# A change to a kernel

A Trainium2 kernel in raw Bass. Each change is traced through the code before it is run; then its result is given, and at the end why.

## The inputs

From the reference program:

~~~python
kernel_name = 'mk_adaln_ffn_d1_seqx_r4_f74301'
_drawn_inputs = setup_inputs
def setup_inputs(seed: int=0):
    np.random.seed(seed)
    _w = jnp.asarray
    def _rec_inputs():
        import jax
        import jax.numpy as jnp
        _rk = jax.random.key(seed)
        x = -1.394e-06 + 0.9999 * jax.random.normal(jax.random.fold_in(_rk, 1), (16, 256, 512), jnp.float32)
        _lenS = 256 - jax.random.randint(jax.random.fold_in(_rk, 7), (16,), 0, max(1, 256 // 4) + 1, jnp.int32)
        _lenS2 = 256 - jax.random.randint(jax.random.fold_in(_rk, 8), (16,), 0, max(1, 256 // 4) + 1, jnp.int32)
        cond_2048 = -0.00499425 + 1.0058 * jax.random.normal(jax.random.fold_in(_rk, 11), (16, 512), jnp.float32)
        return (x, cond_2048)
    x, cond_2048 = _rec_inputs()
    def _L0_cond_setup():
        import jax, jax.numpy as jnp
        import numpy as np
        B, T, D = (16, 128, 512)
        key = jax.random.key(seed)
        k0, k1, k2, k3 = jax.random.split(key, 4)
        scale = 1.0 / np.sqrt(D)
        return {'initial_state': jax.random.normal(k0, (B, D), jnp.float32), 'inputs': jax.random.normal(k1, (B, T, D), jnp.float32), 'W_ih': jax.random.normal(k2, (D, 3 * D), jnp.float32) * scale, 'W_hh': jax.random.normal(k3, (D, 3 * D), jnp.float32) * scale, 'b_ih': jnp.zeros((3 * D,), jnp.float32), 'b_hh': jnp.zeros((3 * D,), jnp.float32)}
    _L0_cond_all = _L0_cond_setup()
    _L0_cond_in = {k: v for k, v in _L0_cond_all.items() if k in ('W_ih', 'W_hh', 'b_ih', 'b_hh')}
    del _L0_cond_all
    def _L0_ffn_setup():
        import jax, jax.numpy as jnp
        import numpy as np
        IN_F, OUT_F = (512, 512)
        N_EXPERTS, RANK, TOP_K = (8, 128, 2)
        key = jax.random.key(seed)
        k_x, k_r, k_a, k_b = jax.random.split(key, 4)
        hidden_states = jax.random.normal(k_x, (4, 1024, IN_F), dtype=jnp.float32)
        router_w = jax.random.normal(k_r, (IN_F, N_EXPERTS), dtype=jnp.float32) * IN_F ** (-0.5)
        Wa = jax.random.normal(k_a, (N_EXPERTS, IN_F, RANK), dtype=jnp.float32) * IN_F ** (-0.5)
        Wb = jax.random.normal(k_b, (N_EXPERTS, RANK, OUT_F), dtype=jnp.float32) * RANK ** (-0.5)
        return {'hidden_states': hidden_states, 'router_w': router_w, 'Wa': Wa, 'Wb': Wb}
    _L0_ffn_all = _L0_ffn_setup()
    _L0_ffn_in = {k: v for k, v in _L0_ffn_all.items() if k in ('router_w', 'Wa', 'Wb')}
    del _L0_ffn_all
    return {'x': x, 'cond_2048': cond_2048, 'L0_cond_W_ih': _L0_cond_in['W_ih'], 'L0_cond_W_hh': _L0_cond_in['W_hh'], 'L0_cond_b_ih': _L0_cond_in['b_ih'], 'L0_cond_b_hh': _L0_cond_in['b_hh'], 'L0_ffn_router_w': _L0_ffn_in['router_w'], 'L0_ffn_Wa': _L0_ffn_in['Wa'], 'L0_ffn_Wb': _L0_ffn_in['Wb']}
def setup_inputs(seed=0):
    import zlib
    import numpy as np
    out = dict(_drawn_inputs(seed))
    spreads = {'L0_cond_b_ih': (0.0, 0.1), 'L0_cond_b_hh': (0.0, 0.1)}
    factors = {}
    for name, (base, spread) in spreads.items():
        noise = np.random.default_rng([zlib.crc32(name.encode()), seed]).standard_normal(out[name].shape)
        drawn = base * np.exp(spread * noise) if base else spread * noise
        out[name] = jnp.asarray(drawn.astype(out[name].dtype))
    for name, factor in factors.items():
        out[name] = (out[name] * factor).astype(out[name].dtype)
    return out
~~~

## The kernel

This version passes the check below. Parts that the changes do not touch are left out, as marked.

~~~python
from contextlib import ExitStack
import concourse.bass as bass
from concourse import mybir
F32 = mybir.dt.float32
F16 = mybir.dt.float16
BF16 = mybir.dt.bfloat16
U32 = mybir.dt.uint32
ALU = mybir.AluOpType
ACT = mybir.ActivationFunctionType
P = 128
PART_SCALE = 128.0
PROD_SCALE = PART_SCALE * PART_SCALE
TERMS = ((0, 0), (0, 1), (1, 0))
NORM_FLOOR = 1e-12
HN, RG, ZG = 0, 1, 2
def wait(eng, sem, value):
    if value > 0:
        eng.wait_ge(sem, value)
def gru_moe_kernel(nc, x, cond, W_ih, W_hh, b_ih, b_hh, router_w, Wa, Wb, out):
    B, T, D = x.shape
    NE, _, R = Wa.shape
# ... lines 22 to 28 stand in the diff
    assert B * 2 == 32 and R == P and D == K * P and K == 4 and NE == S == 8
    x_blocks = x.rearrange("b (n t) d -> n t b d", t=S)
    out_blocks = out.rearrange("b (n t) d -> n t b d", t=S)
    with ExitStack() as ctx:
        def sb(name, shape, dt=F32):
            return ctx.enter_context(nc.sbuf_tensor(name, shape, dt))
        def ps(name, shape):
            return ctx.enter_context(nc.psum_tensor(name, shape, F32))
        def sem(name):
            return ctx.enter_context(nc.semaphore(name))
        whh32 = sb("whh32", [P, K, 3, K, P])
        wih32 = sb("wih32", [P, K, 3, D])
        ih_place = wih32[:, :, :, :].rearrange("p k g n -> p (k g n)")
        hh_place = whh32[:, :, :, :, :].rearrange("p k g j c -> p (k g j c)")
        wb32 = ih_place[:, 0:NE * D].rearrange("p (e n) -> p e n", e=NE)
        wa32 = [place[:, n0:n0 + 2 * NE * R].rearrange("p (k e r) -> p k e r", k=2, e=NE)[:, k, :, :]
# ... lines 45 to 62 stand in the diff
        expert_no = sb("expert_no", [P, NE])
        col_less_row = sb("col_less_row", [P, P])
        ident = sb("ident", [P, P])
        XIN, XS = 5, 3
        cond_sb = sb("cond_sb", [P, P])
        cond_t = sb("cond_t", [P, K, 32])
        xin = sb("xin", [P, XIN, D])
# ... lines 70 to 76 stand in the diff
        hist = sb("hist", [P, HB, K, S, B])
        tr = sb("tr", [P, 3 * K, 32])
        pre = sb("pre", [P, 3, K, B])
        rr = sb("rr", [P, K * B])
        zz = sb("zz", [P, K, B])
        omz = sb("omz", [P, K * B])
        rhn = sb("rhn", [P, K, B])
        npre = sb("npre", [P, K, B])
# ... lines 85 to 87 left out
        hf = sb("hf", [P, 2, K, P], F16)
# ... lines 89 to 104 left out
        y = sb("y", [P, YB, 2, P], F16)
        acc = sb("acc", [P, D])
        outb = sb("outb", [P, D])
        gates = ps("gates", [P, 4 * P])
        zbank = ps("zbank", [P, 4 * P])
        pairs = [ps(f"pairs{i}", [P, 4 * P]) for i in range(2)]
# ... lines 111 to 122 stand in the diff
            return ybanks[m % 2]
        def o_at(m):
            return (nbank, obank)[m % 2] if m < LEFT else last_o[(m - LEFT) % len(last_o)]
# ... lines 126 to 133 stand in the diff
        whh_loaded = [sem(f"whh{k}_loaded") for k in range(K)]
        wih_loaded = [sem(f"wih{k}_loaded") for k in range(K)]
        wa_loaded = [[sem(f"wa{half}{k}_loaded") for k in range(K)] for half in range(2)]
        wb_loaded = [sem(f"wb{e}_loaded") for e in range(NE)]
# ... lines 138 to 141 left out
        first_loaded = [sem(f"first{b}_loaded") for b in range(FIRST)]
# ... lines 143 to 148 left out
        xlo_ready = sem("xlo_ready")
        x_turned = [sem(f"x{i}_turned") for i in range(2)]
# ... lines 151 to 158 stand in the diff
        rh_turned = sem("rh_turned")
        r_summed = sem("r_summed")
        hn_summed = sem("hn_summed")
        z_turned = sem("z_turned")
# ... lines 163 to 171 left out
        both_parts_ready = sem("both_parts_ready")
        hf_ready = sem("hf_ready")
        sq_ready = sem("sq_ready")
        sq_step = sem("sq_step")
        logits_done = sem("logits_done")
# ... lines 177 to 184 left out
        y_done = sem("y_done")
        yhi_ready = sem("yhi_ready")
        y32_ready = sem("y32_ready")
        ylo_ready = sem("ylo_ready")
        o_done = sem("o_done")
        acc_done = sem("acc_done")
# ... lines 191 to 194 left out
        def upper_half(part):
            return sqs[:, part, :].bitcast(BF16).rearrange("p (c h) -> p c h", h=2)[:, :, 1]
# ... lines 197 to 210 stand in the diff
                parts = [whh[:, p, k, :, col * P:(col + 1) * P] for p in range(2)]
                SPLITS.append((whh_loaded[k], 16, src, parts[0], [(src, parts[0], parts[1])]))
        for k in range(K):
            split_ih(k)
        N_IH_SPLITS = len(SPLITS)
# ... lines 216 to 220 left out
        def split_wa(half):
            for k in range(K):
                src = wa32[k][:, half_of(half), :]
                parts = [wa[:, p, k, half_of(half), :] for p in range(2)]
                SPLITS.append((wa_loaded[half][k], 16, src, parts[0], [(src, parts[0], parts[1])]))
        def split_wb(e):
            src = wb32[:, e, :]
# ... lines 228 to 246 left out
        def _(sp):
# ... lines 248 to 253 left out
            def turn_x(b, part, half):
                ks = slice(half * K // 2, (half + 1) * K // 2)
# ... lines 256 to 264 left out
            def load_late(i):
                if i < 2 * K:
                    half, k = i // K, i % K
                    if i == K // 2:
                        sp.wait_ge(weights_split, splits_before(N_GRU_SPLITS))
                    sp.dma_start(wa32[k][:, half_of(half), :], Wa[half_of(half)].rearrange("e (p k) r -> k p e r", k=K)[k]
                                 ).then_inc(wa_loaded[half][k], 16)
                else:
                    e = i - 2 * K
                    sp.dma_start(wb32[:, e, :], Wb[e]).then_inc(wb_loaded[e], 16)
            def beside(n):
                i, s = n // S, n % S
                sp.wait_ge(h_ready, n + 1)
                if LEAD + n < 2 * K + NE:
# ... lines 279 to 281 left out
                if 1 <= i and i + 2 < NB:
                    b = i + 2
# ... lines 284 to 290 stand in the diff
                    if s == 4:
                        sp.wait_ge(xlo_begun, b + 1 - FIRST)
                        turn_x(b, 1, 0)
                    if s == 7:
                        sp.wait_ge(xlo_ready, b + 1)
                        turn_x(b, 1, 1)
                if 1 <= i and i + 3 < NB and s in (2, 3):
                    load_x(i + 3, s - 2)
                if 2 <= i and s in (5, 6):
                    store(i - 2, s - 5)
            sp.wait_ge(consts_ready, 2)
# ... lines 302 to 311 stand in the diff
            for b in (1, 2):
                sp.wait_ge(whh_loaded[b], 16)
                load_first(b)
            sp.wait_ge(weights_split, splits_before(N_IH_SPLITS))
# ... lines 316 to 321 left out
            sp.wait_ge(acc_done, T)
            sp.dma_start(out_blocks[NB - 1, :, :, 0:D // 2], outb[:, 0:D // 2]).then_inc(out_sent, 16)
            sp.wait_ge(out_sent, 32 * (NB - 1) + 16)
            sp.wait_ge(last_half_sent, 16)
        @block.gpsimd
        def _(pool):
            nc.gpsimd.memset(cond_sb[:, :], 0.0).then_inc(consts_ready, 1)
            nc.gpsimd.memset(bias_h[:, :, :], 0.0)
            nc.gpsimd.memset(bias_i[:, :, :], 0.0).then_inc(consts_ready, 1)
# ... lines 331 to 350 left out
            def split_x(b, half, n):
                of = slice(half * D // 2, (half + 1) * D // 2)
                pool.wait_ge(xhi_ready, b + 1)
                pool.wait_ge(x_scaled, b - 2)
# ... lines 355 to 368 stand in the diff
                wait(pool, logits_done, f)
# ... lines 370 to 375 stand in the diff
                pool.wait_ge(yhi_ready, m + 1)
                pool.wait_ge(y32_ready, m + 1)
                wait(pool, o_done, m - YB + 1)
                nc.gpsimd.tensor_tensor(y[:, m % YB, 1, :], y32[:, m % 2, :], y[:, m % YB, 0, :], ALU.subtract
                                        ).then_inc(ylo_ready, 1)
            def invert_norm(f):
# ... lines 382 to 386 left out
                wait(pool, wt_ready, f)
                nc.gpsimd.tensor_tensor(rnorm[:, :], normf[:, :], root_pow[:, :], ALU.pow).then_inc(rnorm_step, 1)
            def gaps(f):
                pool.wait_ge(top_step, f * TOP_STEPS + 1)
                wait(pool, wt_ready, f)
# ... lines 392 to 396 left out
                wait(pool, comb_ready, f)
                for t in range(2):
                    nc.gpsimd.tensor_scalar(pick[:, t, :], expert_no[:, :], top_no[:, t:t + 1], 1 / PROD_SCALE,
                                            ALU.is_equal, ALU.mult).then_inc(pick_ready, 1)
            def combine(f):
                pool.wait_ge(pick_ready, 2 * (f + 1))
                pool.wait_ge(wt_ready, f + 1)
                wait(pool, comb_ready, f)
                nc.gpsimd.tensor_scalar(second[:, :], pick[:, 1, :], wt[:, 1:2], None, ALU.mult
                                        ).then_inc(second_ready, 1)
            def prepare_state():
                pool.wait_ge(cond_turned, 1)
                nc.gpsimd.tensor_scalar(hist[:, past(-1), :, S - 1, :], cond_t[:, :, 0:B], PART_SCALE, None, ALU.mult
                                        ).then_inc(h_ready, 1)
# ... lines 411 to 440 stand in the diff
                for part in range(2):
                    less_upper_half(NB - 1, part)
                for m in range(LAST, T):
                    low_y(m)
                    if m == LAST + 1:
                        invert_norm(NB - 1)
# ... lines 447 to 453 left out
        def _(act):
            for k in range(K):
                if k == 2:
                    act.dma_start(xin[:, 0, :], x_blocks[0]).then_inc(first_loaded[0], 16)
                act.dma_start(wih32[:, k, :, :].rearrange("p g n -> p (g n)"), W_ih[k * P:(k + 1) * P, :]
                              ).then_inc(wih_loaded[k], 16)
            def split_weights(n):
                loaded, count, src, hi, _ = SPLITS[n]
# ... lines 462 to 467 left out
            def split_x(b):
                act.wait_ge(xin_loaded[b % 2], 32 * ((b - FIRST) // 2 + 1))
                wait(act, x_turned[b % 2], 64 * ((b - FIRST) // 2))
                nc.scalar.activation(xh[:, b % 2, 0, :], xin[:, b % XIN, :], ACT.Copy, scale=PART_SCALE
                                     ).then_inc(xhi_ready, 1)
            def scale_x(b):
                wait(act, xlo_ready, b)
                nc.scalar.activation(x128[:, :], xin[:, b % XIN, :], ACT.Copy, scale=PART_SCALE).then_inc(x_scaled, 1)
            def seed(n):
                q = n % 2
                act.wait_ge(pair_done, n // 2 + 1)
                wait(act, rh_turned, n)
                nc.scalar.activation(gates[:, 0:2 * P], pairs[n // 2 % 2][:, 0:2 * P], ACT.Copy,
                                     scale=step_rows[:, q:q + 1]).then_inc(seeded, 1)
            def seed_z(n):
# ... lines 483 to 502 stand in the diff
                                     ).then_inc(both_parts_ready, 1)
            def gru_step(n):
                act.wait_ge(r_summed, n + 1)
                nc.scalar.activation(rr[:, :], pre[:, RG, :, :].rearrange("p k b -> p (k b)"), ACT.Sigmoid,
                                     scale=1 / PROD_SCALE).then_inc(r_ready, 1)
# ... lines 508 to 511 left out
                nc.scalar.activation(zz[:, :, :].rearrange("p k b -> p (k b)"), zpre, ACT.Sigmoid,
                                     scale=1 / PROD_SCALE).then_inc(z_ready, 1)
                nc.scalar.activation(omz[:, :], zpre, ACT.Sigmoid, scale=-1 / PROD_SCALE)
                act.wait_ge(npre_ready, n + 1)
                nc.scalar.activation(nn[:, :], npre[:, :, :].rearrange("p k b -> p (k b)"), ACT.Tanh,
                                     scale=1 / PROD_SCALE).then_inc(n_ready, 1)
# ... lines 518 to 520 left out
            def square(f):
                wait(act, sq_step, (f - 1) * SQ_STEPS + 1)
                act.wait_ge(h_ready, (f + 1) * S + 1)
                nc.scalar.activation(sq[:, :], hist[:, f % HB, :, :, :].rearrange("p k s b -> p (k s b)"), ACT.Square
                                     ).then_inc(sq_ready, 1)
            def gather_states(f, part):
                act.wait_ge(both_parts_ready, 2 * ((f + 1) * S + 1))
                wait(act, logits_done, f)
                nc.scalar.activation(hf[:, part, :, :].rearrange("p k (s b) -> p (k s) b", b=B),
                                     hparts[:, f % HB, :, :, part * B:(part + 1) * B].rearrange(
                                         "p k s b -> p (k s) b"), ACT.Copy).then_inc(hf_ready, 1)
            def read_router(f):
                act.wait_ge(logits_done, f + 1)
                wait(act, top_step, f * TOP_STEPS)
                wait(act, rnorm_step, f * RN_STEPS)
                nc.scalar.activation(router[:, :], router_bank(f)[:, P:P + NE + 1], ACT.Copy).then_inc(router_read, 1)
            def weigh(f):
                act.wait_ge(rnorm_step, (f + 1) * RN_STEPS)
                act.wait_ge(gap_ready, 3 * f + 2)
                wait(act, comb_ready, f)
                nc.scalar.activation(wt[:, :], gap[:, :], ACT.Sigmoid, scale=rnorm[:, :]).then_inc(wt_ready, 1)
            def split_y(m):
                act.wait_ge(y_done, m + 1)
                wait(act, o_done, m - YB + 1)
                nc.scalar.activation(y[:, m % YB, 0, :], y_at(m)[:, 0:P], ACT.Copy, scale=1 / PART_SCALE
                                     ).then_inc(yhi_ready, 1)
                wait(act, ylo_ready, m - 1)
# ... lines 548 to 564 stand in the diff
                    scale_x(i + 2)
                if n == 0:
                    split_first(2)
# ... lines 568 to 574 stand in the diff
                    split_y(m)
                    if m == LAST + 1:
                        read_router(NB - 1)
                    if m == LAST + 2:
                        weigh(NB - 1)
                act.wait_ge(last_half_done, 1)
                act.dma_start(out_blocks[NB - 1, :, :, D // 2:D], outb[:, D // 2:D]).then_inc(last_half_sent, 16)
            act.wait_ge(consts_ready, 4)
            nc.scalar.activation(table_use[:, :], ones[:, :], ACT.Sigmoid)
            for n in range(N_GRU_SPLITS):
# ... lines 585 to 587 left out
                if n == N_IH_SPLITS:
                    keep_biases()
# ... lines 590 to 602 stand in the diff
                copy_high(n)
                beside(n)
            last_experts()
        @block.vector
        def _(dve):
            def split_first(b):
                hi, lo = [xs[:, b, part, :, :].rearrange("p k t -> p (k t)") for part in range(2)]
                dve.wait_ge(xhi_ready, b + 1)
                nc.vector.scalar_tensor_tensor(out=lo, in0=first_banks[b][:, :], scalar=PART_SCALE, in1=hi,
                                               op0=ALU.mult, op1=ALU.subtract).then_inc(xlo_ready, 1)
# ... lines 613 to 628 left out
            def gru_step(n):
# ... lines 630 to 633 left out
                nc.vector.tensor_tensor(pre[:, RG, :, :], tr[:, RG * K:(RG + 1) * K, 0:B],
                                        tr[:, RG * K:(RG + 1) * K, B:2 * B], ALU.add).then_inc(r_summed, 1)
# ... lines 636 to 638 left out
                nc.vector.tensor_tensor(pre[:, HN, :, :], tr[:, HN * K:(HN + 1) * K, 0:B],
                                        tr[:, HN * K:(HN + 1) * K, B:2 * B], ALU.add).then_inc(hn_summed, 1)
                dve.wait_ge(z_turned, n + 1)
                nc.vector.tensor_tensor(pre[:, ZG, :, :], tr[:, 2 * K:3 * K, 0:B], tr[:, 2 * K:3 * K, B:2 * B],
                                        ALU.add).then_inc(z_summed, 1)
                dve.wait_ge(hn_summed, n + 1)
# ... lines 645 to 654 stand in the diff
                dve.wait_ge(n_ready, n + 1)
                nc.vector.scalar_tensor_tensor(out=u[:, :], in0=nn[:, :], scalar=PART_SCALE, in1=omz[:, :],
                                               op0=ALU.mult, op1=ALU.mult).then_inc(u_ready, 1)
                dve.wait_ge(u_ready, n + 1)
                uu = u[:, :].rearrange("p (k b) -> p k b", b=B)
# ... lines 660 to 665 stand in the diff
                nc.vector.max(top[:, :], router[:, 0:NE]).then_inc(top_step, 1)
                dve.wait_ge(top_step, f * TOP_STEPS + 1)
                nc.vector.max_index(top_at[:, :], top[:, :], router[:, 0:NE]).then_inc(top_step, 1)
            def add_expert(m):
                f, e = m // NE, m % NE
                dve.wait_ge(o_done, m + 1)
                if e == NE - 1:
                    wait(dve, out_sent, 32 * f)
                wait(dve, acc_done, m)
                if e == 0:
                    dve.wait_ge(second_ready, f + 1)
                    nc.vector.scalar_tensor_tensor(out=comb[:, :], in0=pick[:, 0, :], scalar=wt[:, 0:1],
                                                   in1=second[:, :], op0=ALU.mult, op1=ALU.add).then_inc(comb_ready, 1)
                    dve.wait_ge(comb_ready, f + 1)
                if m == T - 1:
                    for n0 in (0, D // 2):
                        of = slice(n0, n0 + D // 2)
                        nc.vector.scalar_tensor_tensor(out=outb[:, of], in0=o_at(m)[:, of], scalar=comb[:, e:e + 1],
                                                       in1=acc[:, of], op0=ALU.mult, op1=ALU.add
                                                       ).then_inc(last_half_done if n0 else acc_done, 1)
                    return
                nc.vector.scalar_tensor_tensor(out=(outb if e == NE - 1 else acc)[:, :], in0=o_at(m)[:, :],
                                               scalar=comb[:, e:e + 1],
                                               in1=(xin[:, f % XIN, :] if e == 0 else acc[:, :]),
# ... lines 690 to 695 stand in the diff
                    rank_experts(i - 1)
                if n < FIRST - 1:
                    split_first(n + 1)
                if 0 <= n - 1 < len(SPLITS) - N_GRU_SPLITS:
# ... lines 700 to 705 left out
            for n in range(N_GRU_SPLITS):
                split_weights(n)
                if n == 8:
                    split_first(0)
                if n == 8:
# ... lines 711 to 716 stand in the diff
            last_experts()
        @block.tensor
        def _(pe):
# ... lines 720 to 725 left out
            def product(held, out, lhsT, rhs, start, stop, cols=P, col0=0):
                if held:
                    return matmul_held(out, lhsT, rhs, cols, col0, start, stop)
                return nc.tensor.matmul(out, lhsT, rhs, start=start, stop=stop, skip_group_check=True)
            def turned(b, k, part):
# ... lines 731 to 738 stand in the diff
                mm.then_inc(first_turned, 1)
            def wait_turned(b):
                if b < FIRST:
# ... lines 742 to 792 stand in the diff
                pe.wait_ge(z_seeded, 1)
                pe.wait_ge(both_parts_ready, 2)
                sides = ((gates, slice(0, 2 * P), rh_done), (zbank, slice(2 * P, 3 * P), z_done))
                for pw in range(2):
                    for k in range(K):
# ... lines 798 to 801 left out
                        for bank, cols, done in sides:
                            for j in range(K):
                                mm = nc.tensor.matmul(bank[32 * j:32 * j + 32, 0:cols.stop - cols.start],
                                                      (st if pw else prior)[:, k, :], whh[:, pw, k, j, cols],
                                                      start=False, stop=(pw == 1 and k == K - 1), skip_group_check=True)
                            if pw == 1 and k == K - 1:
                                mm.then_inc(done, 1)
            def state_part(n):
# ... lines 810 to 816 left out
                pe.wait_ge(both_parts_ready, 2 * (n + 1))
                for k in range(K):
                    for j in range(K):
                        mm = nc.tensor.matmul(gates[32 * j:32 * j + 32, 0:2 * P], prior[:, k, :],
                                              whh[:, 0, k, j, 0:2 * P], start=False, stop=(k == K - 1),
                                              skip_group_check=True)
                mm.then_inc(rh_done, 1)
                pe.wait_ge(z_seeded, n + 1)
                for k in range(K):
                    for pw in range(2):
                        for j in range(K):
                            mm = product(pw == 1, zbank[32 * j:32 * j + 32, 0:P], prior[:, k, :],
                                         whh[:, pw, k, j, 2 * P:3 * P], False, pw == 1 and k == K - 1, 2 * B, 32 * j)
                mm.then_inc(z_done, 1)
            def route(f):
                bank = router_bank(f)
                if f == 0:
                    pe.wait_ge(weights_split, splits_before(N_RW_SPLITS))
# ... lines 835 to 842 stand in the diff
                    nc.tensor.matmul(bank[:, P + NE:P + NE + 1], upper_half(part), ones_bf[:, :],
                                     start=(part == 0), stop=(part == 2), skip_group_check=True)
                pe.wait_ge(hf_ready, 2 * (f + 1))
                n = 0
                for k in range(K):
                    for ph, pw in TERMS:
                        mm = product((ph, pw) == (0, 1), bank[:, P:P + NE], hf[:, ph, k, :], rw[:, pw, k, :], n == 0,
# ... lines 850 to 870 stand in the diff
                if m - LEFT in FROM_PAIRS:
                    pe.wait_ge(seeded, T)
                    pe.wait_ge(z_seeded, T)
                elif m - LEFT == FROM_OBANK:
                    pe.wait_ge(acc_done, LEFT)
                elif m - LEFT == FROM_GATES:
                    pe.wait_ge(rh_turned, T)
                elif m - LEFT == FROM_ZBANK:
                    pe.wait_ge(z_turned, T)
                elif m > LEFT:
                    pe.wait_ge(acc_done, m - len(last_o) + 1)
                else:
                    wait(pe, acc_done, m - 1)
            def expert_up(m):
                pe.wait_ge(ylo_ready, m + 1)
                wait_sum_bank(m)
                for n, (ph, pw) in enumerate(TERMS):
# ... lines 888 to 899 stand in the diff
                    for g in range(4):
                        rows = slice(32 * g, 32 * g + 32)
# ... lines 902 to 926 stand in the diff
                expert_up(LEFT)
                expert_up(LEFT + 1)
                for m in range(LAST, T):
                    expert_down(m)
# ... lines 931 to 937 left out
            for g, n_cols in ((gates, 2), (zbank, 1)):
                for c in range(n_cols):
                    mm = nc.tensor.matmul(g[:, c * P:(c + 1) * P], zeros, zeros, start=(c == 0), stop=(c == n_cols - 1),
                                          skip_group_check=True)
                mm.then_inc(primed, 1)
            pe.wait_ge(ident_step, 2)
            turn_first(0)
            put_first_biases()
# ... lines 946 to 958 stand in the diff
            last_experts()
_INS = ['x', 'cond_2048', 'L0_cond_W_ih', 'L0_cond_W_hh', 'L0_cond_b_ih', 'L0_cond_b_hh', 'L0_ffn_router_w',
        'L0_ffn_Wa', 'L0_ffn_Wb']
def kernel(**inputs):
# ... lines 963 to 967 left out
    for name in _INS:
        a = np.ascontiguousarray(inputs[name])
        arrays[f"in_{name}"] = a
        args.append(nc.dram_tensor(f"in_{name}", a.shape, mybir.dt.from_np(a.dtype), kind="ExternalInput").ap())
    shape = inputs['x'].shape
    args.append(nc.dram_tensor("out_0", shape, F32, kind="ExternalOutput").ap())
    gru_moe_kernel(nc, *args)
    return run_bass_kernel_spmd(nc, [arrays], core_ids=[0]).results[0]["out_0"]
~~~

## The check

Each version is built for the chip and then run in the instruction-level simulator with its race detector on. The run must end, and the outputs must be finite and agree with the reference within bounds. A version can fail by a data race, a semaphore race, a deadlock, NaN or inf, wrong values, a read of memory that it has not written, or a refusal by the build. The simulator fills memory that was never written with NaN and refuses most reads of bytes that still belong to an earlier tile.

## Change 1, to the kernel above

~~~diff
--- before.py
+++ after.py
@@ -22,7 +22,10 @@
     K = D // P
     S = P // B
     NB = T // S
-    DOWN, UP, ADD = S + 1, S + 4, S + 4
+    DOWN = (11, 11, 12, 13, 15, 15, 16, 17)
+    UP = (12, 13, 14, 14, 16, 17, 18, 18)
+    FIRST_UNITS = (3, 6, 5)
+    ADD = S + 4
     YB = 6
     AHEAD = 3
     FIRST = 3
@@ -45,18 +48,15 @@
                 for place, n0 in ((ih_place, NE * D), (hh_place, 0)) for k in range(2)]
         rw32 = sb("rw32", [P, K, NE])
         whh = sb("whh", [P, 2, K, K, 3 * P], F16)
-        wx = sb("wx", [P, 2, K, K, 2 * P], F16)
-        win = sb("win", [P, 2, K, K, P], F16)
+        wx = sb("wx", [P, 2, K, K, 3 * P], F16)
         wa = sb("wa", [P, 2, K, NE, R], F16)
         wb = sb("wb", [P, 2, NE, D], F16)
         rw = sb("rw", [P, 2, K, NE], F16)
-        bias_h = sb("bias_h", [P, 3, P])
-        bias_i = sb("bias_i", [P, 2, P])
-        bias_sums = sb("bias_sums", [P, 2 * P])
+        bias_h = sb("bias_h", [P, 4, P])
+        bias_i = sb("bias_i", [P, 3, P])
+        bias_sums = sb("bias_sums", [P, 3 * P])
         spread_rows = sb("spread_rows", [P, P])
         step_rows = sb("step_rows", [P, 2])
-        bias_n = sb("bias_n", [P, K])
-        bias_n_scaled = sb("bias_n_scaled", [P, K])
         ones = sb("ones", [P, 1])
         root_pow = sb("root_pow", [P, 1])
         table_use = sb("table_use", [P, 1])
@@ -70,7 +70,7 @@
         x128 = sb("x128", [P, D])
         xh = sb("xh", [P, 2, 2, D], F16)
         xs = sb("xs", [P, XS, 2, K, P], F16)
-        gi_n = sb("gi_n", [P, 2, K, P])
+        gi_n = sb("gi_n", [P, 2, K, 32])
         HB = 3
         st = sb("st", [P, K, 32], F16)
         hparts = sb("hparts", [P, HB, K, S, 32], F16)
@@ -111,12 +111,16 @@
         nbank = ps("nbank", [P, 4 * P])
         ybanks = [ps(f"ybank{i}", [P, 4 * P]) for i in range(2)]
         obank = ps("obank", [P, 4 * P])
-        LAST, LEFT = T - S, T - UP
+        LAST, LEFT = T - S, T - ADD
         last_o = pairs + [obank, gates, zbank]
         FROM_PAIRS, FROM_OBANK, FROM_GATES, FROM_ZBANK = (0, 1), 2, 3, 4
         first_banks = [obank, ybanks[0], obank]
-        def n_at(b, m):
-            return (ybanks[1], zbank, nbank, obank)[m] if b == 0 else nbank
+        def downs_at(n):
+            if n >= T - 3:
+                return ((LEFT - 1, LEFT), (LEFT + 1,), (LEFT + 2, LEFT + 3))[n - T + 3]
+            return [n - DOWN[e] + e for e in range(NE) if DOWN[e] % S == n % S and n >= DOWN[e]]
+        def ups_at(n):
+            return [n - UP[e] + e for e in range(NE) if UP[e] % S == n % S and n >= UP[e]]
         def router_bank(f):
             return ybanks[1] if f < NB - 1 else nbank
         def y_at(m):
@@ -126,8 +130,6 @@
         consts_ready = sem("consts_ready")
         cond_loaded = sem("cond_loaded")
         bias_loaded = sem("bias_loaded")
-        bias_n_loaded = sem("bias_n_loaded")
-        bias_n_ready = sem("bias_n_ready")
         bias_done = sem("bias_done")
         bias_kept = sem("bias_kept")
         bias_put = sem("bias_put")
@@ -151,8 +153,7 @@
         pair_done = sem("pair_done")
         primed = sem("primed")
         seeded = sem("seeded")
-        gi_done = sem("gi_done")
-        gi_ready = sem("gi_ready")
+        n_turned = sem("n_turned")
         z_seeded = sem("z_seeded")
         rh_done = sem("rh_done")
         z_done = sem("z_done")
@@ -197,14 +198,10 @@
         SQ_STEPS, TOP_STEPS, RN_STEPS = 4, 2, 2
         SPLITS = []
         def split_ih(k):
-            for g in range(2):
+            for g in range(3):
                 src = wih32[:, k, g, :].rearrange("p (j c) -> p j c", j=K)
                 parts = [wx[:, p, k, :, g * P:(g + 1) * P] for p in range(2)]
                 SPLITS.append((wih_loaded[k], 16, src, parts[0], [(src, parts[0], parts[1])]))
-            src = wih32[:, k, 2, :]
-            parts = [win[:, p, k, :, :] for p in range(2)]
-            src = src.rearrange("p (q m) -> p m q", m=K)
-            SPLITS.append((wih_loaded[k], 16, src, parts[0], [(src, parts[0], parts[1])]))
         def split_hh(k):
             for g, col in ((0, RG), (1, ZG), (2, HN)):
                 src = whh32[:, k, g, :, :]
@@ -284,7 +281,6 @@
                     if s == 0:
                         sp.wait_ge(xhi_ready, b + 1)
                         wait(sp, pair_done, S // 2 * (b - XS + 1))
-                        wait(sp, gi_done, K * (b - XS + 1))
                         turn_x(b, 0, 0)
                     if s == 1:
                         turn_x(b, 0, 1)
@@ -302,10 +298,9 @@
             groups = "(g j c) -> j g c"
             sp.dma_start(bias_h[0:P:32, HN, :], b_hh[2 * D:3 * D].rearrange("(j c) -> j c", j=K)).then_inc(bias_loaded, 16)
             sp.dma_start(bias_h[0:P:32, RG:ZG + 1, :], b_hh[0:2 * D].rearrange(groups, g=2, j=K)).then_inc(bias_loaded, 16)
-            sp.dma_start(bias_i[0:P:32, :, :], b_ih[0:2 * D].rearrange(groups, g=2, j=K)).then_inc(bias_loaded, 16)
+            sp.dma_start(bias_i[0:P:32, :, :], b_ih.rearrange(groups, g=3, j=K)).then_inc(bias_loaded, 16)
             for j in range(K):
                 sp.dma_start(cond_sb[32 * j:32 * j + B, :], cond[:, j * P:(j + 1) * P]).then_inc(cond_loaded, 16)
-            sp.dma_start(bias_n[:, :], b_ih[2 * D:3 * D].rearrange("(p k) -> p k", k=K)).then_inc(bias_n_loaded, 16)
             for k in range(K):
                 load_hh(k)
             sp.dma_start(rw32[:, :, :], router_w.rearrange("(p k) e -> p k e", k=K)).then_inc(rw_loaded, 16)
@@ -355,14 +350,10 @@
                 pool.wait_ge(both_parts_ready, 2 * (n + 2))
                 low = nc.gpsimd.tensor_tensor(xh[:, b % 2, 1, of], x128[:, of], xh[:, b % 2, 0, of], ALU.subtract)
                 low.then_inc(xlo_ready if half else xlo_begun, 1)
-            def gather_states(f, part):
-                pool.wait_ge(both_parts_ready, 2 * ((f + 1) * S + 2))
-                wait(pool, logits_done, f)
-                nc.gpsimd.tensor_copy(hf[:, part, :, :].rearrange("p k (s b) -> p (k s) b", b=B),
-                                      hparts[:, f % HB, :, :, part * B:(part + 1) * B].rearrange(
-                                          "p k s b -> p (k s) b")).then_inc(hf_ready, 1)
             def fold_squares(f):
                 pool.wait_ge(sq_ready, f + 1)
+                if f < NB - 1:
+                    pool.wait_ge(both_parts_ready, 2 * ((f + 1) * S + 2))
                 nc.gpsimd.tensor_tensor(sq2[:, :], sq[:, 0:2 * P], sq[:, 2 * P:4 * P], ALU.add).then_inc(sq_step, 1)
             def add_squares(f):
                 pool.wait_ge(sq_step, f * SQ_STEPS + 1)
@@ -370,6 +361,8 @@
                 nc.gpsimd.tensor_tensor(sqs[:, 0, :], sq2[:, 0:P], sq2[:, P:2 * P], ALU.add).then_inc(sq_step, 1)
             def less_upper_half(f, part):
                 pool.wait_ge(sq_step, f * SQ_STEPS + 2 + part)
+                if f < NB - 1:
+                    pool.wait_ge(both_parts_ready, 2 * ((f + 1) * S + 3 + part))
                 nc.gpsimd.tensor_tensor(sqs[:, part + 1, :], sqs[:, part, :], upper_half(part), ALU.subtract
                                         ).then_inc(sq_step, 1)
             def low_y(m):
@@ -411,30 +404,24 @@
                 pool.wait_ge(h_ready, 1)
                 pool.wait_ge(primed, 2)
                 nc.gpsimd.tensor_copy(st[:, :, 0:B], hist[:, past(-1), :, S - 1, :]).then_inc(hhi_ready, 1)
-                pool.wait_ge(bias_n_loaded, 16)
-                nc.gpsimd.tensor_scalar(bias_n_scaled[:, :], bias_n[:, :], PROD_SCALE, None, ALU.mult
-                                        ).then_inc(bias_n_ready, 1)
             prepare_state()
             def beside(n):
                 i, s = n // S, n % S
                 if s == 0 and 1 <= i:
-                    for part in range(2):
-                        gather_states(i - 1, part)
                     fold_squares(i - 1)
                     add_squares(i - 1)
-                    for part in range(2):
-                        less_upper_half(i - 1, part)
-                if s in (2, 5) and 1 <= i and i + 2 < NB:
-                    split_x(i + 2, s // 3, n)
+                if s in (1, 2) and 1 <= i:
+                    less_upper_half(i - 1, s - 1)
                 if s == 3 and 1 <= i:
                     invert_norm(i - 1)
-                if s % 2 and 0 <= n - DOWN:
-                    low_y(n - DOWN)
-                    low_y(n - DOWN + 1)
+                if s == 4 and 1 <= i:
+                    combine(i - 1)
+                if s in (4, 6) and 1 <= i and i + 2 < NB:
+                    split_x(i + 2, s // 6, n)
+                for m in (downs_at(n - 1) + downs_at(n) if s == 1 else [] if s == 0 else downs_at(n)):
+                    low_y(m)
                 if s == 3 and 1 <= i:
                     gaps(i - 1)
-                if s == 4 and 1 <= i:
-                    combine(i - 1)
             def last_experts():
                 fold_squares(NB - 1)
                 add_squares(NB - 1)
@@ -483,20 +470,15 @@
                 q = n % 2
                 act.wait_ge(pair_done, n // 2 + 1)
                 wait(act, z_turned, n)
-                if n == 0:
-                    act.wait_ge(gi_ready, 2)
                 nc.scalar.activation(zbank[:, 0:P], pairs[n // 2 % 2][:, 2 * P:3 * P], ACT.Copy,
                                      scale=step_rows[:, q:q + 1]).then_inc(z_seeded, 1)
             def keep_biases():
                 act.wait_ge(bias_done, 1)
-                nc.scalar.activation(bias_sums[:, :], pairs[1][:, P:3 * P], ACT.Copy).then_inc(bias_kept, 1)
+                nc.scalar.activation(bias_sums[:, :], pairs[1][:, P:4 * P], ACT.Copy).then_inc(bias_kept, 1)
             def put_biases(p):
                 act.wait_ge(z_seeded, 2 * (p - 1))
-                nc.scalar.activation(pairs[p % 2][:, P:3 * P], bias_sums[:, :], ACT.Copy).then_inc(bias_put, 1)
-            def add_gi_bias(b, m):
-                act.wait_ge(gi_done, K * b + m + 1)
-                nc.scalar.activation(gi_n[:, b % 2, m, :], n_at(b, m)[:, 0:P], ACT.Identity,
-                                     bias=bias_n_scaled[:, m:m + 1]).then_inc(gi_ready, 1)
+                act.wait_ge(n_turned, p - 1)
+                nc.scalar.activation(pairs[p % 2][:, P:4 * P], bias_sums[:, :], ACT.Copy).then_inc(bias_put, 1)
             def copy_high(n):
                 act.wait_ge(hhi_ready, n + 2)
                 nc.scalar.activation(hparts[:, past(n), :, n % S, 0:B], st[:, :, 0:B], ACT.Copy
@@ -548,17 +530,16 @@
                 nc.scalar.activation(y32[:, m % 2, :], y_at(m)[:, 0:P], ACT.Copy, scale=1 / PART_SCALE).then_inc(y32_ready, 1)
             def beside(n):
                 i, s = n // S, n % S
-                if s % 2 and 0 <= n - DOWN:
-                    split_y(n - DOWN)
-                    split_y(n - DOWN + 1)
                 if s % 2 == 0 and n + 4 < T:
                     put_biases(n // 2 + 2)
-                if s % 2 and i + 1 < NB:
-                    add_gi_bias(i + 1, s // 2)
+                if s == 7:
+                    square(i)
+                for m in downs_at(n):
+                    split_y(m)
+                if s in (0, 1) and 1 <= i:
+                    gather_states(i - 1, s)
                 if s == 3 and 1 <= i:
                     weigh(i - 1)
-                if s == 0 and 1 <= i:
-                    square(i - 1)
                 if s == SPLIT_AT and i + 3 < NB:
                     split_x(i + 3)
                 if s == SCALE_AT and 1 <= i and i + 2 < NB:
@@ -568,7 +549,6 @@
                 if 0 <= n < len(SPLITS) - N_GRU_SPLITS:
                     split_weights(N_GRU_SPLITS + n)
             def last_experts():
-                square(NB - 1)
                 for part in range(2):
                     gather_states(NB - 1, part)
                 for m in range(LAST, T):
@@ -590,13 +570,8 @@
                     copy_high(-1)
                     act.wait_ge(consts_ready, N_CONST)
                 if n == N_IH_SPLITS + 3:
-                    act.wait_ge(bias_n_ready, 1)
-                    add_gi_bias(0, 0)
-                    add_gi_bias(0, 1)
                     seed(0)
                     seed_z(0)
-            add_gi_bias(0, 2)
-            add_gi_bias(0, 3)
             split_first(1)
             for n in range(T):
                 gru_step(n)
@@ -645,10 +620,9 @@
                 dve.wait_ge(r_ready, n + 1)
                 nc.vector.tensor_tensor(rhn[:, :, :].rearrange("p k b -> p (k b)"), rr[:, :],
                                         pre[:, HN, :, :].rearrange("p k b -> p (k b)"), ALU.mult).then_inc(rhn_ready, 1)
-                if n % S == 0:
-                    dve.wait_ge(gi_ready, K * (n // S + 1))
+                dve.wait_ge(n_turned, n // 2 + 1)
                 dve.wait_ge(rhn_ready, n + 1)
-                nc.vector.tensor_tensor(npre[:, :, :], rhn[:, :, :], gi_n[:, n // S % 2, :, n % S * B:(n % S + 1) * B],
+                nc.vector.tensor_tensor(npre[:, :, :], rhn[:, :, :], gi_n[:, n // 2 % 2, :, n % 2 * B:(n % 2 + 1) * B],
                                         ALU.add).then_inc(npre_ready, 1)
                 dve.wait_ge(z_ready, n + 1)
                 nc.vector.tensor_tensor(v[:, :, :], zz[:, :, :], hist[:, past(n - 1), :, (n - 1) % S, :], ALU.mult)
@@ -660,6 +634,10 @@
                 nc.vector.tensor_tensor(st[:, :, 0:B], uu, v[:, :, :], ALU.add).then_inc(hhi_ready, 1)
                 nc.vector.tensor_tensor(hist[:, past(n), :, n % S, :], uu, v[:, :, :], ALU.add).then_inc(h_ready, 1)
                 high_low(n)
+            def turn_n(p):
+                dve.wait_ge(pair_done, p + 1)
+                nc.vector.transpose(gi_n[:, p % 2, :, :], pairs[p % 2][:, 3 * P:4 * P].rearrange("p (c k) -> p k c", k=K)
+                                    ).then_inc(n_turned, 1)
             def rank_experts(f):
                 dve.wait_ge(router_read, f + 1)
                 wait(dve, gap_ready, 3 * f)
@@ -690,6 +668,8 @@
                                                op0=ALU.mult, op1=ALU.add).then_inc(acc_done, 1)
             def beside(n):
                 i, s = n // S, n % S
+                if s in (0, 2, 5, 6) and n // 2 + 1 < T // 2:
+                    turn_n(n // 2 + 1)
                 if 0 <= n - ADD < T:
                     add_expert(n - ADD)
                 if s == 3 and 1 <= i <= NB:
@@ -711,6 +691,7 @@
                     turn_state()
                 if n == N_IH_SPLITS:
                     low_state()
+            turn_n(0)
             for n in range(T):
                 gru_step(n)
                 beside(n)
@@ -731,8 +712,6 @@
                 return xs[:, b % XS, part, k, :]
             def turn_first(b):
                 pe.wait_ge(first_loaded[b], 16)
-                if b == 2:
-                    pe.wait_ge(gi_ready, K)
                 for k in range(K):
                     mm = nc.tensor.transpose(first_banks[b][:, k * P:(k + 1) * P], xin[:, b, k * P:(k + 1) * P],
                                              ident[:, :])
@@ -742,51 +721,34 @@
                     pe.wait_ge(xlo_ready, b + 1)
                 else:
                     pe.wait_ge(x_turned[b % 2], 64 * ((b - FIRST) // 2 + 1))
-            def pair_part(p, ks):
+            def pair_part(p, units):
                 bank, b, t0 = pairs[p % 2], 2 * p // S, 2 * p % S * B
-                if 0 in ks:
+                if 0 in units:
                     if p == 1:
                         pe.wait_ge(bias_kept, 1)
                     wait(pe, bias_put, p - 1)
                     wait_turned(b)
-                for k in ks:
-                    for ph, pw in TERMS:
-                        for j in range(K):
-                            mm = product((ph, pw) == (0, 1), bank[32 * j:32 * j + 32, P:3 * P],
-                                         turned(b, k, ph)[:, t0:t0 + 2 * B], wx[:, pw, k, j, :], False, k == K - 1,
-                                         2 * B, 32 * j)
-                if K - 1 in ks:
+                for unit in units:
+                    k, (ph, pw) = unit // len(TERMS), TERMS[unit % len(TERMS)]
+                    for j in range(K):
+                        mm = product((ph, pw) == (0, 1) and unit > units[0], bank[32 * j:32 * j + 32, P:4 * P],
+                                     turned(b, k, ph)[:, t0:t0 + 2 * B], wx[:, pw, k, j, :], False,
+                                     unit == K * len(TERMS) - 1, 2 * B, 32 * j)
+                if K * len(TERMS) - 1 in units:
                     mm.then_inc(pair_done, 1)
             def put_first_biases():
                 pe.wait_ge(bias_loaded, 16 * 3)
                 for bank in pairs:
-                    nc.tensor.matmul(bank[:, 0:3 * P], spread_rows[:, :],
+                    nc.tensor.matmul(bank[:, 0:4 * P], spread_rows[:, :],
                                      bias_h[:, :, :].rearrange("p g c -> p (g c)"), start=True, stop=False,
                                      skip_group_check=True)
-                    mm = nc.tensor.matmul(bank[:, P:3 * P], spread_rows[:, :],
+                    mm = nc.tensor.matmul(bank[:, P:4 * P], spread_rows[:, :],
                                           bias_i[:, :, :].rearrange("p g c -> p (g c)"), start=False, stop=True,
                                           skip_group_check=True)
                 mm.then_inc(bias_done, 1)
-            def n_part(b, m, n):
-                for i in range(len(TERMS) * K):
-                    k, (pw, ph) = i // len(TERMS), TERMS[i % len(TERMS)]
-                    if i == 0:
-                        wait_turned(b)
-                        pe.wait_ge(gi_ready, K * b + m)
-                        wait(pe, acc_done, n - UP)
-                    mm = product((pw, ph) == (0, 1), n_at(b, m)[:, 0:P], win[:, pw, k, m, :], turned(b, k, ph),
-                                 i == 0, i == 11)
-                mm.then_inc(gi_done, 1)
             def first_parts(k):
                 pe.wait_ge(weights_split, splits_before(3 * (k + 1)))
-                for m in range(K):
-                    for ph, pw in TERMS:
-                        mm = nc.tensor.matmul(n_at(0, m)[:, 0:P], win[:, pw, k, m, :], turned(0, k, ph),
-                                              start=(m != 1 and k == 0 and (ph, pw) == TERMS[0]), stop=(k == K - 1),
-                                              skip_group_check=True)
-                    if k == K - 1:
-                        mm.then_inc(gi_done, 1)
-                pair_part(0, (k,))
+                pair_part(0, range(3 * k, 3 * k + 3))
             def first_state_part():
                 prior = hparts[:, past(-1), :, S - 1, :]
                 pe.wait_ge(seeded, 1)
@@ -835,8 +797,8 @@
                 if f == NB - 1:
                     pe.wait_ge(acc_done, LEFT - 1)
                 else:
-                    pe.wait_ge(yhi_ready, f * NE + 2)
-                    pe.wait_ge(y32_ready, f * NE + 2)
+                    wait(pe, yhi_ready, f * NE)
+                    wait(pe, y32_ready, f * NE)
                 wait(pe, router_read, f)
                 pe.wait_ge(sq_step, (f + 1) * SQ_STEPS)
                 for part in range(3):
@@ -850,21 +812,36 @@
                                      n == 3 * K - 1)
                         n += 1
                 mm.then_inc(logits_done, 1)
-            def expert_down(m):
+            def wait_first_product(m):
                 f, e = m // NE, m % NE
                 wait(pe, yhi_ready, m - 1)
                 wait(pe, y32_ready, m - 1)
-                if e == 3 and f < NB - 1:
+                if e == 1 and f < NB - 1:
                     pe.wait_ge(router_read, f + 1)
                 if e == 0:
                     pe.wait_ge(both_parts_ready, 2 * ((f + 1) * S + 1))
                 if m in wa_split_at:
                     pe.wait_ge(weights_split, splits_before(wa_split_at[m]))
+            def expert_down(m):
+                f, e = m // NE, m % NE
+                wait_first_product(m)
                 n = 0
                 for k in range(K):
                     for pw, ph in TERMS:
                         mm = product((pw, ph) == (0, 1), y_at(m)[:, 0:P], wa[:, pw, k, e, :],
                                      hparts[:, f % HB, k, :, ph * B:(ph + 1) * B], n == 0, n == 3 * K - 1)
+                        n += 1
+                mm.then_inc(y_done, 1)
+            def expert_down_by_ranks(m):
+                f, e = m // NE, m % NE
+                wait_first_product(m)
+                n = 0
+                for k in range(K):
+                    for pw, ph in TERMS:
+                        for g in range(4):
+                            of = slice(32 * g, 32 * g + 32)
+                            mm = product((pw, ph) == (0, 1), y_at(m)[of, 0:P], wa[:, pw, k, e, of],
+                                         hparts[:, f % HB, k, :, ph * B:(ph + 1) * B], n == 0, n == 3 * K - 1, 32, 32 * g)
                         n += 1
                 mm.then_inc(y_done, 1)
             def wait_sum_bank(m):
@@ -888,12 +865,9 @@
                     mm = product((ph, pw) == (0, 1), o_at(m)[:, :], y[:, m % YB, ph, :], wb[:, pw, m % NE, :],
                                  n == 0, n == 2)
                 mm.then_inc(o_done, 1)
-            def expert_up_by_tokens(m, n):
-                i, s = (n - 1) // S, (n - 1) % S
+            def expert_up_by_tokens(m):
                 pe.wait_ge(ylo_ready, m + 1)
                 wait_sum_bank(m)
-                if o_at(m) is nbank and i + 1 < NB:
-                    pe.wait_ge(gi_ready, K * (i + 1) + s // 2 + 1)
                 if m in wb_split_at:
                     pe.wait_ge(weights_split, splits_before(wb_split_at[m]))
                 for t, (ph, pw) in enumerate(TERMS):
@@ -902,25 +876,23 @@
                         mm = product((ph, pw) == (0, 1), o_at(m)[rows, :], y[:, m % YB, ph, rows], wb[:, pw, m % NE, :],
                                      t == 0, t == 2, 32, 32 * g)
                 mm.then_inc(o_done, 1)
-            def pair_ahead(n, ks):
+            def pair_ahead(n):
                 if n + AHEAD < T:
-                    pair_part((n + AHEAD) // 2, ks)
+                    first = FIRST_UNITS[0 if n % S in (3, 4) else 2 if n % S in (7, 0) else 1]
+                    pair_part((n + AHEAD) // 2, range(first) if n % 2 else range(first if n else 6, K * len(TERMS)))
             def wide_step(n):
                 i, s = n // S, n % S
-                pair_ahead(n, (0,))
                 if s == 3 and 1 <= i:
                     route(i - 1)
-                if 0 <= n - DOWN:
-                    expert_down(n - DOWN)
-                if i + 1 < NB:
-                    n_part(i + 1, s // 2, n)
-                if 0 <= n - DOWN:
-                    expert_down(n - DOWN + 1)
+                for m in downs_at(n):
+                    expert_down(m)
+                pair_ahead(n)
             def grouped_step(n):
-                pair_ahead(n, (2, 3) if n == 0 else (1, 2, 3))
-                if 0 <= n - UP:
-                    expert_up_by_tokens(n - UP, n)
-                    expert_up_by_tokens(n - UP + 1, n)
+                pair_ahead(n)
+                for m in downs_at(n):
+                    expert_down_by_ranks(m)
+                for m in ups_at(n):
+                    expert_up_by_tokens(m)
                 if n == 0:
                     turn_first(2)
             def last_experts():
@@ -946,13 +918,13 @@
             wait_turned(0)
             for k in range(K):
                 first_parts(k)
-            pair_part(1, (0, 1))
+            pair_part(1, range(6))
             turn_first(1)
             first_state_part()
             grouped_step(0)
             for n in range(1, T):
                 state_part(n)
-                if n % 2:
+                if n % S in (3, 7):
                     wide_step(n)
                 else:
                     grouped_step(n)
~~~

### Trace

1. The diff, hunk by hunk.
- Constants: `DOWN`, `UP` become per-expert tuples; `FIRST_UNITS`, `ADD`=12.
- `wx` widens to 3P, `win` goes; `bias_h` [P,4,P], `bias_i` [P,3,P], `bias_sums` 3P; `bias_n*` go.
- `gi_n` becomes [P,2,K,32].
- `LEFT = T - ADD` (116); `downs_at`, `ups_at` replace `n_at`.
- Semaphores `bias_n_*`, `gi_done`, `gi_ready` go; `n_turned` comes.
- `split_ih`: three gates into `wx`.
- SP: `gi_done` wait and `bias_n` load go; `bias_i` takes three gates.
- Pool: `gather_states` goes; new `both_parts_ready` waits; `beside` reordered.
- ACT: biases over P:4P, `n_turned` wait, `add_gi_bias` goes, `square` at s=7, gathers at s=0,1.
- DVE: `turn_n`; `npre` indexed by pair.
- PE: `pair_part` by units, biases over 4P, `n_part` goes, `route` waits, `wait_first_product`, `expert_down_by_ranks`, `pair_ahead`, wide steps at s=3,7.

2. Sizes: S=8, NB=32, T=256, LAST=248, LEFT=244. `wx` grows by exactly what `win` held; the biases grow 1.5 KiB per partition, `gi_n` shrinks 3 KiB. The pair output P:4P is 384 fp32 columns inside one bank.

3. `downs_at`, by s for block i: s=3 gives e0,e1; s=4 e2; s=5 e3; s=7 e4,e5 of block i-1; s=0 e6 and s=1 e7 of block i-2. Steps 251, 252 give 240,241 and 242. Steps 253..255 give (243,244), (245,), (246,247); `last_experts` goes on from 248. Every m appears once, ascending. Pool takes `downs_at(n-1) + downs_at(n)` at s=1 and nothing at s=0, also ascending.

4. `ups_at`: s=4 e0, s=5 e1, s=6 e2,e3 of block i-1; s=0 e4, s=1 e5, s=2 e6,e7 of block i-2. None falls on s=3 or 7, where `wide_step` issues no ups. The last are 240 (n=252), 241, 242 and 243 (n=254); `expert_up(LEFT)` follows with 244. Complete.

5. Can an up wait on an add that DVE has not reached? Up m waits `acc_done >= m-1`, so add m-2, issued in DVE `beside(m+10)`. With m=8f+e the up step is 8f+UP[e]; needed steps 8f+10..17 against 8f+12,13,14,14,16,17,18,18. e=6: add at beside(8f+16), up at 8f+18. e=7: beside(8f+17) against 8f+18. Always earlier. Add m at beside(8f+e+12) needs up m: steps 12..19 against UP, never earlier than the up; the up is issued after `state_part(n)`, so DVE's `gru_step(n)` can finish without it. No cycle.

6. `split_y(m)` waits `o_done >= m-5`, up m-6. e=0: up of (f-1, e2) at 8f+6, split at 8f+11. e=5: (f-1, e7) at 8f+10 against 8f+15. e=7: e1 at 8f+13 against 8f+17. Tail: split 247 at 255 needs up 241 at 253. All behind.

7. Router bank `ybanks[1]`, shared with odd m. `route(f)` at step 8f+11 now waits `yhi_ready`, `y32_ready >= 8f`: split of m=8f-1 (odd, step 8f+9) is the last reader, and 8f is its count. Down e=0 uses `ybanks[0]`; e=1 waits `router_read >= f+1`. Could `read_router` sit behind `split_y(8f+1)` on ACT and lock? It is not in ACT's `beside`; the call that issues it lies in left-out lines (near `gru_step`, 508 to 511), and `weigh(i-1)` at s=3 already depends on it through `invert_norm`, so it precedes `beside`. Its waits (`logits_done` of block f, `top_step` and `rnorm_step` of block f-1) are met without any down of block f.

8. Pool at s=3: `invert_norm`, `low_y` twice, `gaps`. ACT at s=3: two `split_y`, then `weigh`. `low_y` needs the splits, `weigh` needs `gaps`; ACT issues the splits first. `split_y(m)` waits `ylo_ready >= m-1`, earlier on Pool. At s=4 `combine` precedes `split_x` and `low_y(e2)`; DVE's add e=0 waits `second_ready`, met. `split_x` halves: 4//6=0, 6//6=1; SP waits `xlo_begun` at s=4 and `xlo_ready` at s=7. Pool's new waits reach `both_parts_ready >= 2(n+2)` for the step n in hand (s=0: 2(8i+2); s=1,2: 2(8i+3), 2(8i+4)), produced by `copy_high(n)` and `high_low(n)` ahead of the `beside` calls.

9. Pair units. Odd n opens pair (n+3)//2, even n+1 completes it. s=3,4 both use 3; s=7,0 use 5; s=1,2 and s=5,6 use 6. n=0 takes range(6,12) after `pair_part(1, range(6))`. All 12 units once. Held products (units 1,4,7,10) reuse the prior unit's weights: split 3 starts at unit 3, 6 at 6, 5 at unit 5, term (1,0); no range starts on a held unit. In `first_parts`, unit 3k+1 is held after 3k, as before.

10. `gi_n` layout. `turn_n` reads pair columns 3P:4P as "p (c k) -> p k c". Partition 32j+r holds row r of output group j; element (k, c) is feature 128j+4c+k. The 32×32 block transpose puts it at partition 32j+c, slot k: feature 4p+k, the "(p k)" layout the old `bias_n` load and `win` split used. Columns r = step parity × 16 + b match `n % 2 * B`. The bias arrives through `spread_rows` as the r and z biases do, same scale.

11. `turn_n(p)` times: s=0,2,5,6 give p=4i+1..4i+4, plus `turn_n(0)`; last p=127 at n=253. `npre` waits `n_turned >= n//2+1`: pair 4i+3 is turned at 8i+5, used at 8i+6. Overwriting slot p%2: `npre` of pair p-2 is an earlier DVE instruction, and DVE has since waited on `n_ready`, which follows `npre_ready`. `put_biases(p)` at n=2p-4 waits `n_turned >= p-1`, turn of p-2, issued at or before beside(2p-5).

12. Does `turn_n(p)` on DVE meet ACT on bank `pairs[p%2]`? ACT readers are `seed(2p)`, `seed_z(2p)` and the 2p+1 pair. `turn_n(p)` sits in beside(2p-2) (or 2p-1 at s=5) and waits only `pair_done >= p+1`. `seed(n)` waits the same `pair_done` and `rh_turned >= n`. For p=0: ACT runs `seed(0)`, `seed_z(0)` in its prologue on `pairs[0][:, 0:3P]`, DVE runs `turn_n(0)` on `pairs[0][:, 3P:4P]`, both released by `pair_done >= 1`; neither waits on the other. At s=5: p=4i+3, `turn_n` in beside(8i+5) while `seed(8i+6)` is released by `rh_turned >= 8i+6`, raised in step 8i+5; the call site is left out, and no printed wait joins the two. All 128 partitions, one bank. The Trainium skill, page "PSUM — Partial Sum Buffer", states that a ScalarE read and a VectorE read of one bank and quadrant collide even at disjoint columns. Before the change DVE never read a pair bank during the loop. The pair of accesses is unordered.

13. `square(i)` at s=7 waits `h_ready >= 8i+9` and `sq_step >= 4(i-1)+1`, the fold that read `sq`. Gather at s=0,1 waits `logits_done >= f` and its producers. `bias_h[:, 3]` is covered by the whole-tile memset. Removed `gi_ready` waits guarded banks that `n_at` named, which the n gate no longer uses; DVE's guarded `gi_n`, and the `n_turned` wait replaces it.

14. Weighing. Counts, coverage, layouts and waits close; no deadlock and no value fault appear. The one open item is step 12: DVE `turn_n(0)` and ACT `seed(0)` read `pairs[0]` with nothing between them, from the first pair on. Both are reads of disjoint columns, so the outcome depends on the detector counting read against read by bank. The forecast is a PSUM bank conflict, with a pass as the next likeliest result.

Verdict before the run: it fails with a data race (chance of passing: 42 in 100).

### Result

The version failed with a data race.

~~~text
PsumBankConflict: PSUM bank conflict (core 0): DVE READ(pairs1) and the earlier Activation READ(pairs1) both use PSUM bank 3, partitions 0-31, and nothing orders them: the earlier instruction is Activation instruction #86 and engine DVE is only synchronized with Activation instructions through #84.
Prior Instruction I-3262 : ACT Activation wait:S[z_turned]>=6 out=[dt.float32@zbank_set:[[512, 128], [1, 128]]] in=[dt.float32@pairs1_set+256:[[512, 128], [1, 128]], 0, dt.float32@step_rows_set:[[2, 128], [1, 1]], 0] func=ActivationFunctionType.Copy  update:S[z_seeded]++1
Current Instruction I-9577 : DVE StreamTranspose wait:S[pair_done]>=4 out=[dt.float32@gi_n_set+128:[[256, 128], [1, 128]]] in=[dt.float32@pairs1_set+384:[[512, 128], [1, 4], [4, 32]]]  update:S[n_turned]++1
~~~

## Trying a fix

Step 12 found it at s=5: `seed_z(6)` (`z_turned >= 6`, `pairs1+256`) and `turn_n(3)` (`pair_done >= 4`, `pairs1+384`) are unordered. The turn must precede `gru_step(5)`'s transposes; `beside(4)` does that, like the other turns, without a new wait. Prologue turn: likely ordered by weight splits.

~~~diff
--- before.py
+++ after.py
@@ -669,5 +669,5 @@
             def beside(n):
                 i, s = n // S, n % S
-                if s in (0, 2, 5, 6) and n // 2 + 1 < T // 2:
+                if s % 2 == 0 and n // 2 + 1 < T // 2:
                     turn_n(n // 2 + 1)
                 if 0 <= n - ADD < T:
~~~

Every `turn_n(p)` now sits in `beside(2p-2)`, ahead of the step 2p-1 signals that release `seed(2p)` and `seed_z(2p)`. PE finishes pair p in step 2p-2 right after `state_part`, and its `bias_put` wait needs only turn p-2, so no cycle appears. Slot p%2 was last read at step 2p-3, and turns still number 128. The remaining risk is a later fault that the early stop hid. Chance of passing: 80 in 100.

The patched version passed the check.

The pass confirms that the turn in `beside(4)` is ordered against the seeds; the patched version was not run on a chip. It cures the fault and gives up the turn's one-step delay at s=5. "Every `turn_n(p)`" overlooks `turn_n(0)`, issued in the prologue. "must precede" is too strong: a turn that waited for both seeds would also be ordered. The transposes of `gru_step(5)` and the prologue's order are guesses at left-out lines.

## Why change 1 failed

The Trainium skill, page "PSUM — Partial Sum Buffer", gives the rule: two engines may not access one bank and quadrant together, even as two readers of disjoint columns. By that page an overlap on a chip raises `PSUM_COLLISION` and can return wrong reads (not run). Before the change, ACT was the only printed reader of the pair banks inside the main loop; DVE's `add_expert` reads them through `last_o` only after it. So no read there in the loop had to be ordered against another engine's read in the loop.

The trace in hindsight. Step 12 decided it: its s=5 case is the real fault. Step 14 ranked the wrong pair first: "`turn_n(0)` and ACT `seed(0)` read `pairs[0]` with nothing between them". The patched version keeps `turn_n(0)` unchanged and is not flagged. That pair is likely ordered through DVE's `split_weights` waits, which are left out; step 12's "neither waits on the other" for p=0 rested on those lines. Step 1's "`LEFT = T - ADD` (116)" is false: 256 − 12 = 244, as step 2 has. Step 7 rested on the left-out `read_router` call. The failing run settles step 14's doubt: the checker counts read against read within a bank.

To carry over. When a change gives a PSUM bank and quadrant a read or write from a second engine, list every step at which that access is issued. For each step, find the wait, or the chain of waits, that orders it against the other engine's reads and writes in the same bank and quadrant, since one slot placed a step later than the rest can lose the ordering the others inherit.
